# A change to a kernel

A Trainium2 kernel in raw Bass. Each change is traced through the code before it is run; then its result is given, and at the end why.

## The reference

~~~python
import numpy as np
import jax
import jax.numpy as jnp
def _softmax(x, axis=-1):
    return jax.nn.softmax(x, axis=axis)
def _gelu(x):
    return jax.nn.gelu(x, approximate=True)
def _silu(x):
    return jax.nn.silu(x)
def _sigmoid(x):
    return jax.nn.sigmoid(x)
def _layernorm(x, axis=-1, eps=1e-05):
    m = jnp.mean(x, axis=axis, keepdims=True)
    v = jnp.var(x, axis=axis, keepdims=True)
    return (x - m) / jnp.sqrt(v + eps)
def _scatter_add(tgt, idx, src, axis=0):
    return tgt.at[idx].add(src)
def _segment_sum(src, seg, n):
    return jax.ops.segment_sum(src, seg, n)
kernel_name = 'mk_flamingo_gated_d1_seqx_r8_660eb1'
def setup_inputs(seed: int=0):
    np.random.seed(seed)
    _w = jnp.asarray
    def _rec_inputs():
        import jax
        import jax.numpy as jnp
        _rk = jax.random.key(seed)
        x = -0.000125 + 0.9999 * jax.random.normal(jax.random.fold_in(_rk, 1), (2, 256, 512), jnp.float32)
        _lenS = 256 - jax.random.randint(jax.random.fold_in(_rk, 7), (2,), 0, max(1, 256 // 4) + 1, jnp.int32)
        _lenS2 = 512 - jax.random.randint(jax.random.fold_in(_rk, 8), (2,), 0, max(1, 512 // 4) + 1, jnp.int32)
        _ctx_4096P = jax.random.normal(jax.random.fold_in(_rk, 11), (2, 16, 512), jnp.float32)
        _ctx_4096c = jax.random.dirichlet(jax.random.fold_in(_rk, 511), 0.3 * jnp.ones((16,), jnp.float32), (2, 512))
        _ctx_4096t = jnp.einsum('bsk,bkd->bsd', _ctx_4096c, _ctx_4096P)
        _ctx_4096t = _ctx_4096t * jax.lax.rsqrt(jnp.mean(jnp.square(_ctx_4096t)) + 1e-12) * 0.953939
        ctx_4096 = -5.72187e-05 + 0.999849 * (_ctx_4096t + 0.3 * jax.random.normal(jax.random.fold_in(_rk, 611), (2, 512, 512), jnp.float32))
        _g = jax.random.normal(jax.random.fold_in(_rk, 9001), (2, 1), jnp.float32)
        _g = jnp.sign(_g) * jnp.maximum(jnp.abs(_g), 1.0) + (_g == 0) * 1.0
        g_xattn = _g[0]
        g_ffn = _g[1]
        return (x, ctx_4096, g_xattn, g_ffn)
    x, ctx_4096, g_xattn, g_ffn = _rec_inputs()
    def _L0_xattn_setup():
        import jax, jax.numpy as jnp
        import numpy as np
        QMIN = 0.0
        QMAX = 255.0
        def fake_quant(x, scale, zp):
            s = scale.reshape(())
            z = zp.reshape(())
            q = jnp.clip(jnp.round(x / s + z), QMIN, QMAX)
            return (q - z) * s
        key = jax.random.key(seed)
        k1, k2 = jax.random.split(key)
        B, M, K, N = (4, 256, 512, 512)
        x1 = jax.random.normal(k1, (B, M, K), dtype=jnp.float32)
        x2 = jax.random.normal(k2, (B, K, N), dtype=jnp.float32)
        x1_scale = jnp.full((1,), 8.0 / 255.0, dtype=jnp.float32)
        x1_zp = jnp.full((1,), 128.0, dtype=jnp.float32)
        x2_scale = jnp.full((1,), 8.0 / 255.0, dtype=jnp.float32)
        x2_zp = jnp.full((1,), 128.0, dtype=jnp.float32)
        return {'x1': x1, 'x2': x2, 'x1_scale': x1_scale, 'x1_zp': x1_zp, 'x2_scale': x2_scale, 'x2_zp': x2_zp}
    _L0_xattn_all = _L0_xattn_setup()
    _L0_xattn_in = {k: v for k, v in _L0_xattn_all.items() if k in ('x1_scale', 'x1_zp', 'x2_scale', 'x2_zp')}
    del _L0_xattn_all
    def _L0_ffn_setup():
        import jax, jax.numpy as jnp
        import numpy as np
        FP8_MAX = 448.0
        CHUNK = 128
        def _quant_dequant_fp8(x):
            M, K = x.shape
            C = K // CHUNK
            xr = x.reshape(M, C, CHUNK)
            amax = jnp.max(jnp.abs(xr), axis=-1, keepdims=True)
            scale = jnp.maximum(amax, 0.0001) / FP8_MAX
            q = (xr / scale).astype(jnp.float8_e4m3fn)
            deq = q.astype(jnp.float32) * scale
            return deq.reshape(M, K)
        key = jax.random.key(seed)
        k0, k1, k2, k3, k4 = jax.random.split(key, 5)
        B, L, H, I = (2, 512, 512, 1792)
        X0 = jax.random.normal(k0, (B, L, H), dtype=jnp.float32)
        W0 = (jax.random.normal(k1, (I, H), dtype=jnp.float32) * 0.02).astype(jnp.bfloat16)
        bias0 = (jax.random.normal(k2, (I,), dtype=jnp.float32) * 0.02).astype(jnp.bfloat16)
        W1 = (jax.random.normal(k3, (H, I), dtype=jnp.float32) * 0.02).astype(jnp.bfloat16)
        bias1 = (jax.random.normal(k4, (H,), dtype=jnp.float32) * 0.02).astype(jnp.bfloat16)
        return {'X0': X0, 'W0': W0, 'bias0': bias0, 'W1': W1, 'bias1': bias1}
    _L0_ffn_all = _L0_ffn_setup()
    _L0_ffn_in = {k: v for k, v in _L0_ffn_all.items() if k in ('W0', 'bias0', 'W1', 'bias1')}
    del _L0_ffn_all
    return {'x': x, 'ctx_4096': ctx_4096, 'g_xattn': g_xattn, 'g_ffn': g_ffn, 'L0_xattn_x1_scale': _L0_xattn_in['x1_scale'], 'L0_xattn_x1_zp': _L0_xattn_in['x1_zp'], 'L0_xattn_x2_scale': _L0_xattn_in['x2_scale'], 'L0_xattn_x2_zp': _L0_xattn_in['x2_zp'], 'L0_ffn_W0': _L0_ffn_in['W0'], 'L0_ffn_bias0': _L0_ffn_in['bias0'], 'L0_ffn_W1': _L0_ffn_in['W1'], 'L0_ffn_bias1': _L0_ffn_in['bias1']}
def reference(x, ctx_4096, g_xattn, g_ffn, L0_xattn_x1_scale, L0_xattn_x1_zp, L0_xattn_x2_scale, L0_xattn_x2_zp, L0_ffn_W0, L0_ffn_bias0, L0_ffn_W1, L0_ffn_bias1):
    import jax
    import jax.numpy as jnp
    def _L0_xattn_ref(x1, x2, x1_scale, x1_zp, x2_scale, x2_zp):
        import jax, jax.numpy as jnp
        import numpy as np
        QMIN = 0.0
        QMAX = 255.0
        def fake_quant(x, scale, zp):
            s = scale.reshape(())
            z = zp.reshape(())
            q = jnp.clip(jnp.round(x / s + z), QMIN, QMAX)
            return (q - z) * s
        q1 = fake_quant(x1, x1_scale, x1_zp)
        q2 = fake_quant(x2, x2_scale, x2_zp)
        return jnp.matmul(q1, q2)
    def _L0_ffn_ref(X0, W0, bias0, W1, bias1):
        import jax, jax.numpy as jnp
        import numpy as np
        FP8_MAX = 448.0
        CHUNK = 128
        def _quant_dequant_fp8(x):
            M, K = x.shape
            C = K // CHUNK
            xr = x.reshape(M, C, CHUNK)
            amax = jnp.max(jnp.abs(xr), axis=-1, keepdims=True)
            scale = jnp.maximum(amax, 0.0001) / FP8_MAX
            q = (xr / scale).astype(jnp.float8_e4m3fn)
            deq = q.astype(jnp.float32) * scale
            return deq.reshape(M, K)
        B, L, H = X0.shape
        compute_dtype = W0.dtype
        X = X0.astype(compute_dtype).astype(jnp.float32).reshape(-1, H)
        W0d = _quant_dequant_fp8(W0.astype(jnp.float32))
        W1d = _quant_dequant_fp8(W1.astype(jnp.float32))
        Xd = _quant_dequant_fp8(X)
        D = Xd @ W0d.T + bias0.astype(jnp.float32)
        D = jax.nn.gelu(D, approximate=False)
        D = D.astype(compute_dtype).astype(jnp.float32)
        Dd = _quant_dequant_fp8(D)
        E = Dd @ W1d.T + bias1.astype(jnp.float32)
        return E.astype(compute_dtype).reshape(B, L, H)
    x = x + jnp.tanh(g_xattn[0]) * _L0_xattn_ref(_layernorm(x, axis=-1), ctx_4096, L0_xattn_x1_scale, L0_xattn_x1_zp, L0_xattn_x2_scale, L0_xattn_x2_zp)
    x = x + jnp.tanh(g_ffn[0]) * _L0_ffn_ref(_layernorm(x, axis=-1), L0_ffn_W0, L0_ffn_bias0, L0_ffn_W1, L0_ffn_bias1)
    return x
_drawn_inputs = setup_inputs
def setup_inputs(seed=0):
    import zlib
    import numpy as np
    out = dict(_drawn_inputs(seed))
    spreads = {}
    factors = {'L0_ffn_W0': 4.362, 'L0_ffn_bias0': 8.0, 'L0_ffn_W1': 4.159, 'L0_ffn_bias1': 48.32}
    for name, (base, spread) in spreads.items():
        noise = np.random.default_rng([zlib.crc32(name.encode()), seed]).standard_normal(out[name].shape)
        drawn = base * np.exp(spread * noise) if base else spread * noise
        out[name] = jnp.asarray(drawn.astype(out[name].dtype))
    for name, factor in factors.items():
        out[name] = (out[name] * factor).astype(out[name].dtype)
    return out
~~~

## The kernel

This version passes the check below.

~~~python
from contextlib import ExitStack
import concourse.bass as bass
from concourse import mybir
ALU = mybir.AluOpType
ACT = mybir.ActivationFunctionType
AX = mybir.AxisListType
F32 = mybir.dt.float32
F32R = mybir.dt.float32r
BF16 = mybir.dt.bfloat16
U16 = mybir.dt.uint16
U8 = mybir.dt.uint8
I32 = mybir.dt.int32
P = 128
FP8_MAX = 448.0
AMAX_FLOOR = 1e-4
LN_EPS = 1e-5
ROOT_MAGIC = 0x5F3759DF
ROOT_STEPS = 12
UNIT = 4
BUFS = 4
YBUFS = 3
DIAGS = 6
W1_BEFORE_X = 2
SHARES = [0, 0, 0, 0, 0, 3, 3, 3, 3, 3, 3, 3, 3, 3, 3, 3, 3, 3, 3, 3, 3, 3, 3, 3, 3]
def plan(HC, IC, TT):
    half = (IC + 1) // 2 // UNIT * UNIT + (UNIT if (IC + 1) // 2 % UNIT else 0)
    parts = [(0, half), (half, IC - half)]
    w0 = [("w0", k, 0, 2 * HC) for k in range(IC // 2)]
    xg = [("x", k, 0, 2 * HC) for k in range(TT // 2)]
    w1 = [("w1", h, c, n) for h in range(HC) for c, n in parts]
    dg = [("d", i, c, n) for i in range(TT) for c, n in parts]
    groups = w0 + w1[:W1_BEFORE_X] + xg + w1[W1_BEFORE_X:] + dg
    units = []
    for kind, k, c0, n in groups:
        if kind in ("w0", "x"):
            units.append([(kind, 2 * k + r, 0, HC) for r in range(2)])
        else:
            units.append([(kind, k, c, min(UNIT, c0 + n - c)) for c in range(c0, c0 + n, UNIT)])
    return groups, units
def gated_ffn(nc, x, ctx_in, g_xattn, g_ffn, s1, z1, s2, z2, W0, bias0, W1, bias1, out):
    B, S, H = x.shape
    K = ctx_in.shape[1]
    I = W0.shape[0]
    TOK = B * S
    TT = TOK // P
    TB = S // P
    HC = H // P
    IC = I // P
    KC = K // P
    assert K == H and KC == UNIT and HC == UNIT and IC % 2 == 0 and TT % 2 == 0
    groups, units = plan(HC, IC, TT)
    G = len(groups)
    first_unit = [sum(len(u) for u in units[:g]) for g in range(G + 1)]
    X0 = next(g for g in range(G) if groups[g][0] == "x")
    D0 = next(g for g in range(G) if groups[g][0] == "d")
    XEND = X0 + TT // 2
    QW = 2 * UNIT
    INV = 1.0 / (FP8_MAX * FP8_MAX)
    COLS = [(c, min(UNIT, IC - c)) for c in range(0, IC, UNIT)]
    JOBS = [(i, c, w) for i in range(TT) for c, w in COLS]
    slots = list(range(XEND, D0))
    jobs_at = {g: [n for n in range(len(JOBS)) if n * len(slots) // len(JOBS) == g - XEND] for g in slots}
    ATT_AT = {1 + i: i for i in range(TT)}
    X1_AT = {3 + i: i for i in range(TT)}
    ROOT_AT = {3 + 1: (0, 0), 3 + 2: (0, 8), 3 + 3: (2, 0), 3 + 4: (2, 8)}
    NORM_AT = {5 + i: i for i in range(TT)}
    MOVE_AT = {n: n for n in range(TT)}
    CTX_AT = {0 + n: n for n in range(2 * B)}
    assert 3 + TT - 2 <= X0 + TT // 2 - 3
    ACT_CHUNKS = [SHARES[g] for g in range(G)]
    with ExitStack() as ctx:
        def sb(name, shape, dt):
            return ctx.enter_context(nc.sbuf_tensor(name, shape, dt))
        def sem(name):
            return ctx.enter_context(nc.semaphore(name))
        xs = sb("xs", [P, TT, H], F32)
        cs = sb("cs", [P, B, KC, H], F32)
        w0s = sb("w0s", [P, IC, H], BF16)
        w1s = sb("w1s", [P, HC, I], BF16)
        b0s = sb("b0s", [1, I], BF16)
        b1s = sb("b1s", [1, H], BF16)
        prow = sb("prow", [1, 6], F32)
        ones = sb("ones", [1, P], F32)
        ident = sb("ident", [P, P], F32)
        scale_row = sb("scale_row", [1, P], BF16)
        pc = sb("pc", [P, 6], F32)
        S1, Z1, S2, Z2, GX, GF = [pc[:, n:n + 1] for n in range(6)]
        rs = sb("rs", [P, 2], F32)
        nz = sb("nz", [P, 2], F32)
        th = sb("th", [P, 2], F32)
        ss12 = sb("ss12", [P, 1], F32)
        att_gain = sb("att_gain", [P, 1], F32)
        stats = sb("stats", [P, TT, nc.vector.BN_STATS_DIM], F32)
        mv = sb("mv", [P, TT, nc.vector.BN_AGGR_DIM], F32)
        ve = sb("ve", [P, TT], F32)
        vh = sb("vh", [P, TT], F32)
        rr = sb("rr", [P, TT], F32)
        rstd = sb("rstd", [P, TT], F32)
        nmr = sb("nmr", [P, TT], F32)
        qx_scale = sb("qx_scale", [P, TT], F32)
        qx_mean = sb("qx_mean", [P, TT], F32)
        qx_bias = sb("qx_bias", [P, TT], F32)
        ln = sb("ln", [P, TT, H], F32)
        lq = sb("lq", [P, TT, H], U8)
        cq = sb("cq", [P, B, KC, H], U8)
        q1t = sb("q1t", [P, KC, TOK], F32)
        xb = sb("xb", [P, TT, H], BF16)
        am = sb("am", [P, BUFS, QW], F32)
        amf = sb("amf", [P, BUFS, QW], F32)
        qr = sb("qr", [P, BUFS, QW], F32)
        yy = sb("yy", [P, YBUFS, QW * P], F32)
        mag = sb("mag", [P, BUFS, QW * P], BF16)
        tt = sb("tt", [P, BUFS, QW * P], BF16)
        diag = sb("diag", [P, DIAGS, UNIT, P], BF16)
        w0t = sb("w0t", [P, HC, I], F32R)
        xt = sb("xt", [P, HC, TOK], F32R)
        w1t = sb("w1t", [P, IC, H], F32R)
        dt_ = sb("dt_", [P, 2, IC, P], F32R)
        dact = w0s[:, :, :].rearrange("p t h -> p (t h)")[:, 0:TT * I].rearrange("p (i n) -> p i n", i=TT)
        assert TT * I <= IC * H
        eb = sb("eb", [P, 2, H], BF16)
        tbank = ctx.enter_context(nc.psum_tensor("tbank", [P, 2, 512], F32))
        abank = ctx.enter_context(nc.psum_tensor("abank", [P, 2, 512], F32))
        fbank = ctx.enter_context(nc.psum_tensor("fbank", [P, 2, 512], F32))
        ebank = ctx.enter_context(nc.psum_tensor("ebank", [P, 2, 512], F32))
        FBANKS = [fbank[:, 0, :], fbank[:, 1, :], abank[:, 0, :], abank[:, 1, :]]
        x_in = [sem(f"x_in{b}") for b in range(B)]
        ctx_sem = [sem(f"ctx_sem{b}") for b in range(B)]
        w0_in = [sem(f"w0_in{n}") for n in range(IC // 2)]
        w1_in = [sem(f"w1_in{h}") for h in range(HC)]
        bias_in = sem("bias_in")
        par_in = sem("par_in")
        const_ready = sem("const_ready")
        ident_step = sem("ident_step")
        par_bc = sem("par_bc")
        par_ready = sem("par_ready")
        tanh_ready = sem("tanh_ready")
        dve_step = sem("dve_step")
        qx_ready = sem("qx_ready")
        norm_ready = sem("norm_ready")
        lq_step = sem("lq_step")
        fq_ready = sem("fq_ready")
        cq_step = sem("cq_step")
        cq_ready = sem("cq_ready")
        q1_tr = sem("q1_tr")
        q1_ready = sem("q1_ready")
        att_done = sem("att_done")
        x1_ready = sem("x1_ready")
        xb_ready = sem("xb_ready")
        amax_ready = sem("amax_ready")
        scale_ready = sem("scale_ready")
        y_dve = sem("y_dve")
        y_act = sem("y_act")
        exp_ready = sem("exp_ready")
        t_ready = sem("t_ready")
        diag_ready = sem("diag_ready")
        tr_done = sem("tr_done")
        op_ready = sem("op_ready")
        f1_done = sem("f1_done")
        d_ready = sem("d_ready")
        f2_done = sem("f2_done")
        e_ready = sem("e_ready")
        res_ready = sem("res_ready")
        out_sem = sem("out_sem")
        x_d = x.rearrange("b (t p) h -> p (b t) h", p=P)
        ctx_d = ctx_in.rearrange("b (c p) n -> p b c n", p=P)
        w0_d = W0.rearrange("(t p) h -> p t h", p=P)
        w1_d = W1.rearrange("(t p) i -> p t i", p=P)
        out_d = out.rearrange("b (t p) h -> p (b t) h", p=P)
        def source(g):
            kind, k, c0, n = groups[g]
            if kind == "w0":
                return w0s[:, 2 * k:2 * k + 2, :].rearrange("p t h -> p (t h)")
            if kind == "x":
                return xb[:, 2 * k:2 * k + 2, :].rearrange("p t h -> p (t h)")
            return (w1s if kind == "w1" else dact)[:, k, c0 * P:(c0 + n) * P]
        def acts(g):
            return sum(n > 0 for n in ACT_CHUNKS[:g + 1])
        def wait_y_free(eng, g):
            if g >= YBUFS:
                eng.wait_ge(t_ready, first_unit[g - YBUFS + 1])
        def wait_mag_free(eng, g):
            if g >= BUFS:
                eng.wait_ge(tr_done, first_unit[g - BUFS + 1])
        block = ctx.enter_context(nc.Block())
        @block.sync
        def _(sp):
            sp.dma_start(w0s[:, 0:2, :], w0_d[:, 0:2, :]).then_inc(w0_in[0], 16)
            for b in range(B):
                sp.dma_start(xs[:, b * TB:(b + 1) * TB, :], x_d[:, b * TB:(b + 1) * TB, :]).then_inc(x_in[b], 16)
            for n, v in enumerate((s1, z1, s2, z2, g_xattn, g_ffn)):
                sp.dma_start(prow[:, n:n + 1], v.rearrange("(a n) -> a n", a=1)).then_inc(par_in, 16)
            for n in range(1, IC // 2):
                sp.dma_start(w0s[:, 2 * n:2 * n + 2, :], w0_d[:, 2 * n:2 * n + 2, :]).then_inc(w0_in[n], 16)
                if n <= B:
                    sp.dma_start(cs[:, n - 1], ctx_d[:, n - 1]).then_inc(ctx_sem[n - 1], 16)
            for h in range(HC):
                sp.dma_start(w1s[:, h, :], w1_d[:, h, :]).then_inc(w1_in[h], 16)
            sp.dma_start(b0s[:, :], bias0.rearrange("(a n) -> a n", a=1)).then_inc(bias_in, 16)
            sp.dma_start(b1s[:, :], bias1.rearrange("(a n) -> a n", a=1)).then_inc(bias_in, 16)
            for i in range(TT):
                sp.wait_ge(res_ready, i + 1)
                sp.dma_start(out_d[:, i, :], xs[:, i, :]).then_inc(out_sem, 16)
            sp.wait_ge(out_sem, 16 * TT)
        @block.gpsimd
        def _(pool):
            pool.memset(ones[:, :], 1.0).then_inc(const_ready, 1)
            pool.memset(scale_row[:, :], FP8_MAX * FP8_MAX).then_inc(const_ready, 1)
            pool.memset(ident[:, :], 0.0).then_inc(ident_step, 1)
            pool.wait_ge(ident_step, 1)
            pool.affine_select(out=ident[:, :], in_=ident[:, :], compare_op=ALU.not_equal, fill=1.0, base=0,
                               pattern=[[-1, P]], channel_multiplier=1).then_inc(const_ready, 1)
            def diagonals(g):
                pool.wait_ge(amax_ready, g + 1)
                c = 0
                for j, (_, _, _, w) in enumerate(units[g]):
                    u = first_unit[g] + j
                    if u >= DIAGS:
                        pool.wait_ge(tr_done, u - DIAGS + 1)
                    src = amf[:, g % BUFS, c:c + w].unsqueeze(2).broadcast_to((P, w, P))
                    pool.affine_select(out=diag[:, u % DIAGS, 0:w, :], in_=src, compare_op=ALU.is_equal, fill=0.0,
                                       base=0, pattern=[[0, w], [-1, P]], channel_multiplier=1).then_inc(diag_ready, 1)
                    c += w
            for g in range(G):
                diagonals(g)
        @block.vector
        def _(dve):
            steps = [0]
            def mark(ins):
                steps[0] += 1
                ins.then_inc(dve_step, 1)
                return steps[0]
            def chain(ins):
                dve.wait_ge(dve_step, mark(ins))
            def moments(i):
                chain(dve.bn_stats(stats[:, i, :], xs[:, i, :]))
                return mark(dve.bn_aggr(mv[:, i, :], stats[:, i, :]))
            root_at = [0]
            def root_step(tiles, n):
                a, h, r, y = ve[:, tiles], vh[:, tiles], rstd[:, tiles], rr[:, tiles]
                dve.wait_ge(dve_step, root_at[0])
                if n == 0:
                    ins = dve.tensor_scalar(a, mv[:, tiles, 1], LN_EPS, None, ALU.add)
                elif n == 1:
                    ins = dve.tensor_scalar(r.bitcast(I32), a.bitcast(I32), -0.5, float(ROOT_MAGIC), ALU.mult, ALU.add)
                elif n == 2:
                    ins = dve.tensor_scalar(h, a, -0.5, None, ALU.mult)
                elif n % 3 == 0:
                    ins = dve.tensor_tensor(y, r, r, ALU.mult)
                elif n % 3 == 1:
                    ins = dve.tensor_tensor(y, y, h, ALU.mult)
                else:
                    ins = dve.scalar_tensor_tensor(out=r, in0=y, scalar=1.5, in1=r, op0=ALU.add, op1=ALU.mult)
                root_at[0] = mark(ins)
            def minus_mean(tiles):
                dve.wait_ge(dve_step, root_at[0])
                dve.scalar_tensor_tensor(out=nmr[:, tiles], in0=mv[:, tiles, 0], scalar=-1.0, in1=rstd[:, tiles],
                                         op0=ALU.mult, op1=ALU.mult).then_inc(norm_ready, 1)
            def between(g, n):
                if g in ROOT_AT:
                    first_tile, n0 = ROOT_AT[g]
                    tiles = slice(first_tile, first_tile + 2)
                    if n0 + n < ROOT_STEPS:
                        root_step(tiles, n0 + n)
                    elif n0 + n == ROOT_STEPS:
                        minus_mean(tiles)
            at_amax = {}
            def amax(g):
                kind, k, c0, n = groups[g]
                if kind == "w0":
                    dve.wait_ge(w0_in[k], 16)
                elif kind == "x":
                    dve.wait_ge(xb_ready, 2 * k + 2)
                elif kind == "w1":
                    dve.wait_ge(w1_in[k], 16)
                else:
                    done = [m for m, (i, c, w) in enumerate(JOBS) if i == k and c < c0 + n][-1] + 1
                    dve.wait_ge(d_ready, done)
                at_amax[g] = mark(dve.tensor_reduce(am[:, g % BUFS, 0:n], source(g).rearrange("p (c e) -> p c e", e=P),
                                                    AX.X, ALU.max, apply_absolute_value=True))
            def floor_amax(g):
                n = groups[g][3]
                if g >= BUFS:
                    dve.wait_ge(diag_ready, first_unit[g - BUFS + 1])
                dve.wait_ge(dve_step, at_amax[g])
                dve.tensor_scalar(amf[:, g % BUFS, 0:n], am[:, g % BUFS, 0:n], AMAX_FLOOR, None,
                                  ALU.max).then_inc(amax_ready, 1)
            def invert(g):
                n = groups[g][3]
                dve.wait_ge(amax_ready, g + 1)
                dve.reciprocal(qr[:, g % BUFS, 0:n], amf[:, g % BUFS, 0:n]).then_inc(scale_ready, 1)
            def divide(g):
                n = groups[g][3] - ACT_CHUNKS[g]
                wait_y_free(dve, g)
                dve.wait_ge(scale_ready, g + 1)
                r = qr[:, g % BUFS, 0:n].unsqueeze(2).broadcast_to((P, n, P))
                dve.tensor_tensor(yy[:, g % YBUFS, 0:n * P].rearrange("p (c e) -> p c e", e=P),
                                  source(g)[:, 0:n * P].rearrange("p (c e) -> p c e", e=P), r,
                                  ALU.mult).then_inc(y_dve, 1)
            def mask(g):
                bits = mag[:, g % BUFS, 0:groups[g][3] * P].bitcast(U16)
                dve.wait_ge(exp_ready, g + 1)
                return mark(dve.tensor_scalar(bits, bits, 0x7F80, 0x8040, ALU.bitwise_and, ALU.bitwise_or))
            def floor(g, at):
                m = mag[:, g % BUFS, 0:groups[g][3] * P]
                dve.wait_ge(dve_step, at)
                return mark(dve.tensor_scalar(m, m, -24.0 * 2.0 ** -6, None, ALU.min))
            def add_up(g, at):
                if ACT_CHUNKS[g]:
                    dve.wait_ge(y_act, acts(g))
                wait_mag_free(dve, g)
                dve.wait_ge(dve_step, at)
                c = 0
                for j, (_, _, _, w) in enumerate(units[g]):
                    cols = slice(c * P, (c + w) * P)
                    dve.scalar_tensor_tensor(out=tt[:, g % BUFS, cols], in0=yy[:, g % YBUFS, cols], scalar=FP8_MAX,
                                             in1=mag[:, g % BUFS, cols], op0=ALU.mult,
                                             op1=ALU.subtract).then_inc(t_ready, 1)
                    c += w
                    between(g, 6 + j)
            def finish(i):
                dve.wait_ge(e_ready, i + 1)
                dve.scalar_tensor_tensor(out=xs[:, i, :], in0=eb[:, i % 2, :], scalar=th[:, 1:2], in1=xs[:, i, :],
                                         op0=ALU.mult, op1=ALU.add).then_inc(res_ready, 1)
            amax(0)
            floor_amax(0)
            invert(0)
            divide(0)
            for i in range(TT):
                dve.wait_ge(x_in[i // TB], 16)
                at = moments(i)
            dve.wait_ge(par_bc, 1)
            chain(dve.tensor_copy(pc[:, :], ebank[:, 0, 0:6]))
            dve.tensor_scalar(nz[:, 0:1], Z1, -1.0, None, ALU.mult)
            dve.tensor_scalar(nz[:, 1:2], Z2, -1.0, None, ALU.mult)
            at_rs = mark(dve.reciprocal(rs[:, 0:1], S1))
            dve.reciprocal(rs[:, 1:2], S2)
            dve.tensor_tensor(ss12[:, :], S1, S2, ALU.mult).then_inc(par_ready, 1)
            root_at[0] = at
            for n in range(ROOT_STEPS):
                root_step(slice(0, TT), n)
            dve.wait_ge(dve_step, root_at[0])
            dve.wait_ge(dve_step, at_rs)
            chain(dve.tensor_scalar(qx_scale[:, :], rstd[:, :], rs[:, 0:1], None, ALU.mult))
            chain(dve.tensor_tensor(qx_mean[:, :], mv[:, :, 0], qx_scale[:, :], ALU.mult))
            dve.tensor_scalar(qx_bias[:, :], qx_mean[:, :], -1.0, Z1, ALU.mult, ALU.add).then_inc(qx_ready, 1)
            amax(1)
            floor_amax(1)
            invert(1)
            for g in range(G):
                if g == 3:
                    dve.wait_ge(tanh_ready, 1)
                    dve.wait_ge(par_ready, 1)
                    chain(dve.tensor_tensor(att_gain[:, :], th[:, 0:1], ss12[:, :], ALU.mult))
                if g in X1_AT:
                    i = X1_AT[g]
                    dve.wait_ge(att_done, i + 1)
                    dve.scalar_tensor_tensor(out=xs[:, i, :], in0=FBANKS[i], scalar=att_gain[:, 0:1], in1=xs[:, i, :],
                                             op0=ALU.mult, op1=ALU.add).then_inc(x1_ready, 1)
                    dve.wait_ge(x1_ready, i + 1)
                    root_at[0] = moments(i)
                if g + 1 < G:
                    divide(g + 1)
                between(g, 0)
                if g + 2 < G:
                    amax(g + 2)
                between(g, 1)
                at = mask(g)
                between(g, 2)
                if g + 2 < G:
                    floor_amax(g + 2)
                between(g, 3)
                at = floor(g, at)
                between(g, 4)
                if g + 2 < G:
                    invert(g + 2)
                between(g, 5)
                add_up(g, at)
                if g >= D0 + 4 and (g - D0) % 2 == 0:
                    finish((g - D0) // 2 - 2)
            for i in range((G - 1 - D0) // 2 - 1, TT):
                finish(i)
        @block.scalar
        def _(act):
            def quant_x(i):
                act.wait_ge(qx_ready, 1)
                act.activation(lq[:, i, :], xs[:, i, :], ACT.Identity, scale=qx_scale[:, i:i + 1],
                               bias=qx_bias[:, i:i + 1]).then_inc(lq_step, 1)
            def lift_x(i):
                act.wait_ge(lq_step, i + 1)
                act.activation(ln[:, i, :], lq[:, i, :], ACT.Identity, bias=nz[:, 0:1]).then_inc(fq_ready, 1)
            def quant_ctx(n):
                b, c = n // 2, n % 2 * (KC // 2)
                part = slice(c, c + KC // 2)
                act.wait_ge(ctx_sem[b], 16)
                act.activation(cq[:, b, part], cs[:, b, part], ACT.Identity, scale=rs[:, 1:2], bias=Z2).then_inc(cq_step, 1)
                act.wait_ge(cq_step, n + 1)
                act.activation(cs[:, b, part], cq[:, b, part], ACT.Identity, bias=nz[:, 1:2]).then_inc(cq_ready, 1)
            def move_q1(i):
                act.wait_ge(q1_tr, i + 1)
                act.activation(q1t[:, :, i * P:(i + 1) * P], FBANKS[i].rearrange("p (c t) -> p c t", c=KC),
                               ACT.Copy).then_inc(q1_ready, 1)
            def normalise(i):
                act.wait_ge(norm_ready, i // 2 + 1)
                act.activation(xb[:, i, :], xs[:, i, :], ACT.Identity, scale=rstd[:, i:i + 1],
                               bias=nmr[:, i:i + 1]).then_inc(xb_ready, 1)
            def divide(g):
                n = groups[g][3]
                act.wait_ge(scale_ready, g + 1)
                wait_y_free(act, g)
                src = source(g)
                for c in range(n - ACT_CHUNKS[g], n):
                    ins = act.activation(yy[:, g % YBUFS, c * P:(c + 1) * P], src[:, c * P:(c + 1) * P], ACT.Copy,
                                         scale=qr[:, g % BUFS, c:c + 1])
                ins.then_inc(y_act, 1)
            def exponent(g):
                n = groups[g][3] * P
                if ACT_CHUNKS[g]:
                    act.wait_ge(y_act, acts(g))
                act.wait_ge(y_dve, g + 1)
                wait_mag_free(act, g)
                act.activation(mag[:, g % BUFS, 0:n], yy[:, g % YBUFS, 0:n], ACT.Copy,
                               scale=16.0 * FP8_MAX).then_inc(exp_ready, 1)
            def move(g):
                for j, (kind, k, c, w) in enumerate(units[g]):
                    u = first_unit[g] + j
                    act.wait_ge(tr_done, u + 1)
                    src = tbank[:, u % 2, 0:w * P].rearrange("p (c t) -> p c t", c=w)
                    if kind == "w0":
                        dst = w0t[:, :, k * P:(k + 1) * P]
                    elif kind == "x":
                        dst = xt[:, :, k * P:(k + 1) * P]
                    elif kind == "w1":
                        dst = w1t[:, c:c + w, k * P:(k + 1) * P]
                    else:
                        if k >= 2:
                            act.wait_ge(f2_done, k - 1)
                        dst = dt_[:, k % 2, c:c + w, :]
                    act.activation(dst, src, ACT.Copy).then_inc(op_ready, 1)
            def gelu(n):
                i, c, w = JOBS[n]
                act.wait_ge(f1_done, n + 1)
                act.activation(dact[:, i, c * P:(c + w) * P], FBANKS[n % 4][:, 0:w * P], ACT.Gelu,
                               scale=INV).then_inc(d_ready, 1)
            def second(i):
                act.wait_ge(f2_done, i + 1)
                if i >= 2:
                    act.wait_ge(res_ready, i - 1)
                act.activation(eb[:, i % 2, :], ebank[:, i % 2, :], ACT.Copy, scale=INV).then_inc(e_ready, 1)
            if ACT_CHUNKS[0]:
                divide(0)
            exponent(0)
            act.wait_ge(par_ready, 1)
            act.activation(th[:, :], pc[:, 4:6], ACT.Tanh).then_inc(tanh_ready, 1)
            for i in range(TT):
                quant_x(i)
                if i:
                    lift_x(i - 1)
            lift_x(TT - 1)
            for g in range(G + 1):
                if g + 1 < G:
                    if ACT_CHUNKS[g + 1]:
                        divide(g + 1)
                    exponent(g + 1)
                if g >= 1:
                    move(g - 1)
                    for n in jobs_at.get(g - 1, ()):
                        gelu(n)
                if g in MOVE_AT:
                    move_q1(MOVE_AT[g])
                if g in CTX_AT:
                    quant_ctx(CTX_AT[g])
                if g in NORM_AT:
                    normalise(NORM_AT[g])
                if g >= D0 + 3 and (g - D0) % 2 == 1:
                    second((g - D0) // 2 - 1)
            for i in range((G - D0 - 1) // 2, TT):
                second(i)
        @block.tensor
        def _(pe):
            pe.wait_ge(par_in, 6 * 16)
            pe.wait_ge(const_ready, 3)
            pe.matmul(ebank[:, 0, 0:6], ones[:, :], prow[:, :], start=True, stop=True).then_inc(par_bc, 1)
            def turn_q1(i):
                pe.wait_ge(fq_ready, i + 1)
                for c in range(KC):
                    last = pe.transpose(FBANKS[i][:, c * P:(c + 1) * P], ln[:, i, c * P:(c + 1) * P], ident[:, :])
                last.then_inc(q1_tr, 1)
            def attend(i):
                pe.wait_ge(q1_ready, i + 1)
                pe.wait_ge(cq_ready, 2 * (i // TB) + 2)
                for c in range(KC):
                    last = pe.matmul(FBANKS[i], q1t[:, c, i * P:(i + 1) * P], cs[:, i // TB, c, :],
                                     start=(c == 0), stop=(c == KC - 1))
                last.then_inc(att_done, 1)
            def turn(g):
                q = g % BUFS
                c0 = 0
                for j, (_, _, _, w) in enumerate(units[g]):
                    u = first_unit[g] + j
                    pe.wait_ge(t_ready, u + 1)
                    pe.wait_ge(diag_ready, u + 1)
                    if u >= 2:
                        pe.wait_ge(op_ready, u - 1)
                    for c in range(w):
                        dst = tbank[:, u % 2, c * P:(c + 1) * P]
                        cols = slice((c0 + c) * P, (c0 + c + 1) * P)
                        pe.matmul(dst, tt[:, q, cols], diag[:, u % DIAGS, c, :], start=True, stop=False)
                        last = pe.matmul(dst, mag[:, q, cols], diag[:, u % DIAGS, c, :], start=False, stop=True)
                    last.then_inc(tr_done, 1)
                    c0 += w
            def first(n):
                i, c0, w = JOBS[n]
                if n < 4:
                    pe.wait_ge(x1_ready, n + 1)
                else:
                    pe.wait_ge(d_ready, n - 3)
                bank = FBANKS[n % 4][:, 0:w * P]
                pe.matmul(bank, scale_row[:, :], b0s[:, c0 * P:(c0 + w) * P], start=True, stop=False)
                for c in range(HC):
                    last = pe.matmul(bank, xt[:, c, i * P:(i + 1) * P], w0t[:, c, c0 * P:(c0 + w) * P],
                                     start=False, stop=(c == HC - 1))
                last.then_inc(f1_done, 1)
            def second(g):
                _, i, c0, n = groups[g]
                bank = ebank[:, i % 2, :]
                if c0 == 0:
                    if i >= 2:
                        pe.wait_ge(e_ready, i - 1)
                    pe.matmul(bank, scale_row[:, :], b1s[:, :], start=True, stop=False)
                for j, (_, _, c1, w) in enumerate(units[g]):
                    pe.wait_ge(op_ready, first_unit[g] + j + 1)
                    for c in range(c1, c1 + w):
                        last = pe.matmul(bank, dt_[:, i % 2, c, :], w1t[:, c, :], start=False, stop=(c == IC - 1))
                if c0 + n == IC:
                    last.then_inc(f2_done, 1)
            for i in range(TT):
                turn_q1(i)
            for g in range(G):
                turn(g)
                if g in ATT_AT:
                    attend(ATT_AT[g])
                if g == XEND:
                    pe.wait_ge(bias_in, 2 * 16)
                    pe.wait_ge(op_ready, first_unit[XEND])
                for n in jobs_at.get(g, ()):
                    first(n)
                if g > D0:
                    second(g - 1)
            second(G - 1)
_INS = ['x', 'ctx_4096', 'g_xattn', 'g_ffn', 'L0_xattn_x1_scale', 'L0_xattn_x1_zp', 'L0_xattn_x2_scale',
        'L0_xattn_x2_zp', 'L0_ffn_W0', 'L0_ffn_bias0', 'L0_ffn_W1', 'L0_ffn_bias1']
def kernel(**inputs):
    import numpy as _np
    import concourse.bacc as _bacc
    from concourse import mybir as _mybir
    from concourse.bass_utils import run_bass_kernel_spmd as _run
    nc = _bacc.Bacc("TRN2", target_bir_lowering=False, num_devices=1)
    arrays, args = {}, []
    for name in _INS:
        a = _np.ascontiguousarray(inputs[name])
        arrays[f"in_{name}"] = a
        args.append(nc.dram_tensor(f"in_{name}", a.shape, _mybir.dt.from_np(a.dtype), kind="ExternalInput").ap())
    o = nc.dram_tensor("out_0", inputs["x"].shape, _mybir.dt.float32, kind="ExternalOutput").ap()
    gated_ffn(nc, *args, o)
    r = _run(nc, [arrays], core_ids=[0])
    return r.results[0]["out_0"]
~~~

## The check

Each version is built for the chip and then run in the instruction-level simulator with its race detector on. The run must end, and the outputs must be finite and agree with the reference within bounds. A version can fail by a data race, a semaphore race, a deadlock, NaN or inf, wrong values, a read of memory that it has not written, or a refusal by the build. The simulator fills memory that was never written with NaN and refuses most reads of bytes that still belong to an earlier tile. The race detector takes semaphore waits and drains, with what follows from them, as order. Queue order serves between TensorE's matmuls and transposes, except in the row-tile case below; on another engine it does not order a compute instruction's write after an earlier compute instruction's read, whatever the distance. It also counts as data races, when nothing orders them, two engines on one PSUM bank and 32-partition quadrant, reads included; two matmuls from different row tiles of one tiling mode into one bank and quadrant; and two Pool instructions in which different Q7 cores both read or both write the same 16 partitions, the cores being counted from each operand's start partition. A wait on an engine's compute instruction covers its earlier compute instructions. Most reads of SBUF or PSUM bytes last written under another tensor's name are refused, padding included.

## Change 1, to the kernel above

~~~diff
--- before.py
+++ after.py
@@ -20,8 +20,8 @@
 BUFS = 4
 YBUFS = 3
 DIAGS = 6
-W1_BEFORE_X = 2
-SHARES = [0, 0, 0, 0, 0, 3, 3, 3, 3, 3, 3, 3, 3, 3, 3, 3, 3, 3, 3, 3, 3, 3, 3, 3, 3]
+W1_BEFORE_X = 4
+SHARES = [0, 0, 0, 0, 0, 4, 4, 4, 4, 4, 4, 4, 4, 4, 4, 4, 4, 4, 4, 4, 4, 4, 4, 4, 4]
 def plan(HC, IC, TT):
     half = (IC + 1) // 2 // UNIT * UNIT + (UNIT if (IC + 1) // 2 % UNIT else 0)
     parts = [(0, half), (half, IC - half)]
@@ -61,12 +61,12 @@
     slots = list(range(XEND, D0))
     jobs_at = {g: [n for n in range(len(JOBS)) if n * len(slots) // len(JOBS) == g - XEND] for g in slots}
     ATT_AT = {1 + i: i for i in range(TT)}
-    X1_AT = {3 + i: i for i in range(TT)}
-    ROOT_AT = {3 + 1: (0, 0), 3 + 2: (0, 8), 3 + 3: (2, 0), 3 + 4: (2, 8)}
-    NORM_AT = {5 + i: i for i in range(TT)}
+    X1_AT = {5 + i: i for i in range(TT)}
+    ROOT_AT = {5 + 1: (0, 0), 5 + 2: (0, 8), 5 + 3: (2, 0), 5 + 4: (2, 8)}
+    NORM_AT = {7 + i: i for i in range(TT)}
     MOVE_AT = {n: n for n in range(TT)}
-    CTX_AT = {0 + n: n for n in range(2 * B)}
-    assert 3 + TT - 2 <= X0 + TT // 2 - 3
+    CTX_AT = {0 + n - 1: n for n in range(1, 2 * B)}
+    assert 5 + TT - 2 <= X0 + TT // 2 - 3
     ACT_CHUNKS = [SHARES[g] for g in range(G)]
     with ExitStack() as ctx:
         def sb(name, shape, dt):
@@ -190,10 +190,12 @@
                 sp.dma_start(xs[:, b * TB:(b + 1) * TB, :], x_d[:, b * TB:(b + 1) * TB, :]).then_inc(x_in[b], 16)
             for n, v in enumerate((s1, z1, s2, z2, g_xattn, g_ffn)):
                 sp.dma_start(prow[:, n:n + 1], v.rearrange("(a n) -> a n", a=1)).then_inc(par_in, 16)
+            sp.dma_start(cs[:, 0], ctx_d[:, 0]).then_inc(ctx_sem[0], 16)
             for n in range(1, IC // 2):
                 sp.dma_start(w0s[:, 2 * n:2 * n + 2, :], w0_d[:, 2 * n:2 * n + 2, :]).then_inc(w0_in[n], 16)
-                if n <= B:
-                    sp.dma_start(cs[:, n - 1], ctx_d[:, n - 1]).then_inc(ctx_sem[n - 1], 16)
+                if n == 2:
+                    for b in range(1, B):
+                        sp.dma_start(cs[:, b], ctx_d[:, b]).then_inc(ctx_sem[b], 16)
             for h in range(HC):
                 sp.dma_start(w1s[:, h, :], w1_d[:, h, :]).then_inc(w1_in[h], 16)
             sp.dma_start(b0s[:, :], bias0.rearrange("(a n) -> a n", a=1)).then_inc(bias_in, 16)
@@ -348,7 +350,15 @@
             floor_amax(1)
             invert(1)
             for g in range(G):
-                if g == 3:
+                if g + 1 < G:
+                    divide(g + 1)
+                between(g, 0)
+                if g + 2 < G:
+                    amax(g + 2)
+                between(g, 1)
+                at = mask(g)
+                between(g, 2)
+                if g == 5:
                     dve.wait_ge(tanh_ready, 1)
                     dve.wait_ge(par_ready, 1)
                     chain(dve.tensor_tensor(att_gain[:, :], th[:, 0:1], ss12[:, :], ALU.mult))
@@ -359,14 +369,6 @@
                                              op0=ALU.mult, op1=ALU.add).then_inc(x1_ready, 1)
                     dve.wait_ge(x1_ready, i + 1)
                     root_at[0] = moments(i)
-                if g + 1 < G:
-                    divide(g + 1)
-                between(g, 0)
-                if g + 2 < G:
-                    amax(g + 2)
-                between(g, 1)
-                at = mask(g)
-                between(g, 2)
                 if g + 2 < G:
                     floor_amax(g + 2)
                 between(g, 3)
@@ -452,6 +454,7 @@
             exponent(0)
             act.wait_ge(par_ready, 1)
             act.activation(th[:, :], pc[:, 4:6], ACT.Tanh).then_inc(tanh_ready, 1)
+            quant_ctx(0)
             for i in range(TT):
                 quant_x(i)
                 if i:
~~~

### Trace

**Step 1. The hunks.**
- Constants: `W1_BEFORE_X` 2 to 4; `SHARES` 3 to 4 from group 5. These touch group order, slots, and the `yy` split between ACT and DVE.
- Schedules: `X1_AT`, `ROOT_AT`, `NORM_AT` move by two; `CTX_AT` becomes n-1 for n=1..3; the assert follows.
- SP: the loads of `cs[:, 0]` and `cs[:, 1]` change place (`ctx_sem`).
- DVE: `divide`, `between(g,0)`, `amax`, `between(g,1)`, `mask`, `between(g,2)` now precede the attention-gain and X1 block (`xs`, `stats`, `mv`, `root_at`); the gain is taken at g=5.
- ACT: `quant_ctx(0)` before the `quant_x` loop.

**Step 2. Plan numbers.** TT=4, HC=4, IC=14, KC=4. `half` is 7//4*4+4 = 8, so the parts are (0,8) and (8,6). Groups: w0 0..6, w1 7..10, x 11..12, w1 13..16, d 17..24. G=25, which is the length of `SHARES`. X0=11, XEND=13, D0=17. The assert reads 7 <= 10. Groups have 8 or 6 chunks, so DVE divides 4 or 2 and ACT divides 4, in disjoint columns of `yy`. Neither count is zero. Every group from 6 to 9 has two units, so `between` reaches n=7 in each.

**Step 3. Do four slots for sixteen jobs deadlock?** Slots are 13..16, with jobs 0-3 at 13 up to 12-15 at 16. At PE trip 14, `turn(14)` runs and then `first(4)` waits `d_ready` 1. ACT trip 14 runs `exponent(15)`, `move(13)`, `gelu(0)`, and the last waits `f1_done` 1, issued in PE trip 13. `exponent(15)` needs `y_dve` 16 from DVE trip 14, which waits on nothing later. At DVE trip 15, `amax(17)` asks `d_ready` 2, from ACT trip 14. `amax(19)` at trip 17 asks 6, from ACT trip 15; `amax(23)` at trip 21 asks 14, from ACT trip 17. Each producer comes earlier, so no cycle forms.

**Step 4. Does `gelu` overwrite `w0s` while it is still read?** `dact` is a view of `w0s`, 4*1792 = 14*512 columns. The first `gelu` waits `f1_done`, behind `pe.wait_ge(op_ready, first_unit[XEND])`, that is, after every move through group 12. Those follow the DVE and ACT divides of groups 0..6 through `y_dve`, `y_act` and `t_ready`. Ordered.

**Step 5. Context.** `quant_ctx(0)` reads `rs`, `nz` and `Z2` after `act.wait_ge(par_ready, 1)`, whose increment sits on the `ss12` instruction issued after the reciprocals and the `nz` writes; a wait covers earlier instructions. The order n=0,1,2,3 keeps `cq_step >= n+1` right. `attend(0)` at PE trip 1 needs `cq_ready` 2, from ACT trip 0; `attend(2)` at PE trip 3 needs 4, from ACT trip 2. SP issues both context loads with no wait before them, each with its own semaphore. Nothing to pursue here.

**Step 6. Waits around X1 and normalisation.** DVE trip 5 waits `att_done` 1, from PE trip 1. ACT trip 7 runs `normalise(0)`, waiting `norm_ready` 1, given at `between(7,4)` in DVE trip 7. That trip needs `exp_ready` 8, from ACT trip 6. DVE trip 9's `amax(11)` asks `xb_ready` 2, from ACT trip 8, whose `exponent(9)` uses DVE trip 8's divide. DVE trip 10 issues `divide(11)` before `amax(12)` asks `xb_ready` 4, so ACT trip 10 can get through `exponent(11)` to `normalise(3)`. No deadlock.

**Step 7. Is `mv` ready when the root starts?** `X1_AT` is {5:0, 6:1, 7:2, 8:3}; `ROOT_AT[6] = (0, 0)` works on tiles 0 and 1. In trip 6 the new order is:
- `divide(7)`;
- `between(6,0)`, which is `root_step(slice(0,2), 0)`: `dve.tensor_scalar(a, mv[:, tiles, 1], LN_EPS, None, ALU.add)`;
- `amax(8)`; `between(6,1)`, the magic guess from `a`; `mask(6)`; `between(6,2)`, `h = -0.5*a`;
- only then `i = X1_AT[6] = 1`: `xs` tile 1 is updated and `root_at[0] = moments(i)` writes `mv[:, 1]`.

So step 0 reads tile 1's variance before `moments(1)` of this phase. The bytes are written: the opening loop ran `moments(i)` over the raw `x`. The value is therefore the variance of `x`, about 1. In the version before the change, the X1 block stood at the top of the trip, ahead of `between(g,0)`, so the same one-trip offset was sufficient. Nothing later rereads the variance: steps 3..11 use only `h`, `r` and `y`.

**Step 8. Tiles 2 and 3.** In trip 7 the block runs `moments(2)`, ahead of trip 8. In trip 8, `ROOT_AT[8] = (2, 0)` reads `mv[:, 2:4, 1]` at `between(8,0)`, while `moments(3)` follows `between(8,2)`. Tile 3 is stale in the same way. Tiles 0 and 2 are right, since their moments come in trips 5 and 7.

**Step 9. Is this also a race?** `bn_aggr` writes `mv[:, 1]` after step 0 read it on the same engine, where queue order does not serve. But step 0 is marked, and step 1 begins with `dve.wait_ge(dve_step, root_at[0])`, which reaches step 0's mark before `bn_aggr` is issued. Step 2 reads only `a`. The later `root_at[0] = moments(i)` is a higher count and covers step 2's mark before step 4 reads `h`. `minus_mean` in trip 7 reads `mv[:, 0:2, 0]` after step 11, which waited `moments(2)`'s mark and hence `moments(1)`. No unordered pair arises; the detector has nothing to object to here.

**Step 10. Size of the error.** `x1 = x + tanh(g)*att`. Each attention element sums 512 products of unit-scale values, a standard deviation around 20, and |g| is at least 1, so tanh is at least 0.76. The variance of `x1` is in the hundreds, while the stale one is near 1. `rstd` for tiles 1 and 3 is then over ten times too large, and `nmr` uses that same `rstd` with the fresh mean. `xb` is centred but scaled too high; the chunk amax rescales, so `xt` carries the factor into the matmul, GELU and output. Half the tokens get an FFN term wrong by a large factor. Could it become NaN? Values near 50 in bf16 and sums in fp32 stay far from overflow, and Newton's iteration converges on the stale but positive variance. The result stays finite.

**Step 11. Forecast.** The schedule, semaphores, aliasing and operand forms appear to hold. The moved X1 block leaves the inverse root of tiles 1 and 3 based on the variance before attention, on every schedule. Finite but wrong outputs are expected, with no race or hang ahead of them.

Verdict before the run: it gives wrong values (chance of passing: 3 in 100).

### Result

The version gave wrong values.

~~~text
output 0 (2, 256, 512): relative error 2.983e+00 (under 2e-2 is asked for); farthest at (1, 153, 237): -385.8606872558594 for -35.01325988769531
~~~

## Trying a fix

Steps 7, 8 and 10 found this fault: `root_step` 0 in `between(6, 0)` and `between(8, 0)` uses stale variances of tiles 1 and 3. The farthest element, (1, 153, 237), is token 409, in tile 3; -385.86 for -35.01 fits its inflated `rstd`, as does 2.983 overall.

~~~diff
--- before.py
+++ after.py
@@ -353,10 +353,7 @@
                 if g + 1 < G:
                     divide(g + 1)
-                between(g, 0)
                 if g + 2 < G:
                     amax(g + 2)
-                between(g, 1)
                 at = mask(g)
-                between(g, 2)
                 if g == 5:
                     dve.wait_ge(tanh_ready, 1)
@@ -370,4 +367,7 @@
                     dve.wait_ge(x1_ready, i + 1)
                     root_at[0] = moments(i)
+                between(g, 0)
+                between(g, 1)
+                between(g, 2)
                 if g + 2 < G:
                     floor_amax(g + 2)
~~~

Steps 0 to 2 now follow `moments(1)` in trip 6 and `moments(3)` in trip 8, and wait for its mark through `root_at[0]`. The X1 block stays behind `divide`, `amax` and `mask`. `minus_mean` keeps its trips 7 and 9, so `norm_ready` and `amax(12)` keep their order. The moved steps wait only on earlier `dve_step` marks, so no cycle is added. The remaining risk is an unrelated fault in the new shares or slots that the wrong values hid. Chance of passing: 94 in 100.

The patched version passed the check.

The pass confirms that wrong values were the only fault the check met. The patch cures the fault: step 0 now runs after the block's moments in trips 6 and 8, and the block keeps its new place. It gives up the interleaving of three root steps with `divide`, `amax` and `mask` in trips 6 to 9. The patched version was not run on a chip.

## Why change 1 failed

The rule follows from the printed code: the vector queue issues in program order, and its waits on `dve_step` order a read after its own writes already issued, so none can supply a value produced later in the stream. The first kernel was protected by having the X1 block ahead of `between(g, 0)`. A chip would be harmed too: step 0 has finished, by the `dve_step` waits, before the later write is issued, so it uses the old value.

The trace in hindsight. Step 7 decided it, and step 8 carried it to tile 3. Step 9 held: no race was reported, and `dve_step` orders step 0's read before `bn_aggr` writes. Step 10's magnitudes are estimates that the finite, wrong output fits. Recounted and sound: 25 groups, `d_ready` 2, 6 and 14, `norm_ready` 1 at `between(7,4)`.

Two details are false, neither touching the verdict. Step 1 says that both context loads change place, but only `cs[:, 0]` moves: `cs[:, 1]` is still issued right after the `w0s` load with n=2. Step 2's split holds only from group 5: in groups 0 to 4 `SHARES` is 0, so DVE divides all 8 chunks and ACT none.

The end of both runs settles that steps 3 and 6 were right about deadlock, and the pass of the patched version fits steps 4 and 5.

To carry over. When a producer block moves within a software-pipelined loop, check every consumer spread over the numbered slots of that trip, and ask whether an older phase already filled the same buffer, since then the stale read can give finite wrong values and neither a race nor NaN.
